# Splitting the transpose PSUM bank into an fp32 half and an fp16 half, and reordering the per-tile steps of TensorE, ScalarE and VectorE around it

A Trainium2 kernel in raw Bass, reviewed for correctness before it was run.

## The reference

~~~python
import numpy as np
import jax
import jax.numpy as jnp
def _softmax(x, axis=-1):
    return jax.nn.softmax(x, axis=axis)
def _gelu(x):
    return jax.nn.gelu(x, approximate=True)
def _silu(x):
    return jax.nn.silu(x)
def _sigmoid(x):
    return jax.nn.sigmoid(x)
def _layernorm(x, axis=-1, eps=1e-05):
    m = jnp.mean(x, axis=axis, keepdims=True)
    v = jnp.var(x, axis=axis, keepdims=True)
    return (x - m) / jnp.sqrt(v + eps)
def _scatter_add(tgt, idx, src, axis=0):
    return tgt.at[idx].add(src)
def _segment_sum(src, seg, n):
    return jax.ops.segment_sum(src, seg, n)
kernel_name = 'mk_prb_d1_jaxref_r4_421ae0'
def setup_inputs(seed: int=0):
    np.random.seed(seed)
    _w = jnp.asarray
    def _L0_attn_setup():
        import jax, jax.numpy as jnp
        import numpy as np
        D_MODEL = 256
        N_HEADS = 16
        HEAD_DIM = D_MODEL // N_HEADS
        BUCKET = 64
        key = jax.random.key(seed)
        k1, k2, k3 = jax.random.split(key, 3)
        B, T = (4, 1024)
        x = jax.random.normal(k1, (B, T, D_MODEL), dtype=jnp.float32)
        W_qkv = jax.random.normal(k2, (3 * D_MODEL, D_MODEL), dtype=jnp.float32) * D_MODEL ** (-0.5)
        W_out = jax.random.normal(k3, (D_MODEL, D_MODEL), dtype=jnp.float32) * D_MODEL ** (-0.5)
        return {'x': x, 'W_qkv': W_qkv, 'W_out': W_out}
    _L0_attn_in = _L0_attn_setup()
    def _L0_ffn_setup():
        import jax, jax.numpy as jnp
        import numpy as np
        BLOCK = 16
        _GRID = jnp.array([0.0, 0.5, 1.0, 1.5, 2.0, 3.0, 4.0, 6.0], dtype=jnp.float32)
        _MID = jnp.array([0.25, 0.75, 1.25, 1.75, 2.5, 3.5, 5.0], dtype=jnp.float32)
        def fp4_quant_dequant(x):
            shape = x.shape
            xb = x.reshape(shape[:-1] + (shape[-1] // BLOCK, BLOCK))
            scale = jnp.max(jnp.abs(xb), axis=-1, keepdims=True) / 6.0
            scale = jnp.maximum(scale, jnp.float32(1e-12))
            xn = xb / scale
            idx = jnp.searchsorted(_MID, jnp.abs(xn))
            q = _GRID[idx] * jnp.sign(xn) * scale
            return q.reshape(shape)
        def fp4_linear(x, w):
            xq = fp4_quant_dequant(x)
            wq = fp4_quant_dequant(w)
            return jnp.einsum('bsk,nk->bsn', xq, wq)
        key = jax.random.key(seed)
        k1, k2, k3, k4 = jax.random.split(key, 4)
        H, I = (256, 704)
        x = jax.random.normal(k1, (4, 1024, H), dtype=jnp.float32)
        w_gate = jax.random.normal(k2, (I, H), dtype=jnp.float32) * 0.02
        w_up = jax.random.normal(k3, (I, H), dtype=jnp.float32) * 0.02
        w_down = jax.random.normal(k4, (H, I), dtype=jnp.float32) * 0.02
        return {'x': x, 'w_gate': w_gate, 'w_up': w_up, 'w_down': w_down}
    _L0_ffn_in = _L0_ffn_setup()
    _d = {'L0_attn_x': _L0_attn_in['x'], 'L0_attn_W_qkv': _L0_attn_in['W_qkv'], 'L0_attn_W_out': _L0_attn_in['W_out'], 'L0_ffn_w_gate': _L0_ffn_in['w_gate'], 'L0_ffn_w_up': _L0_ffn_in['w_up'], 'L0_ffn_w_down': _L0_ffn_in['w_down']}
    _x0 = _d['L0_attn_x']
    _d['L0_attn_x'] = jax.random.normal(jax.random.fold_in(jax.random.key(seed), 1), (8, 2048, 256), dtype=_x0.dtype)
    del _x0
    return _d
def reference(L0_attn_x, L0_attn_W_qkv, L0_attn_W_out, L0_ffn_w_gate, L0_ffn_w_up, L0_ffn_w_down):
    def _L0_attn_ref(x, W_qkv, W_out):
        import jax, jax.numpy as jnp
        import numpy as np
        D_MODEL = 256
        N_HEADS = 16
        HEAD_DIM = D_MODEL // N_HEADS
        BUCKET = 64
        B, T, _ = x.shape
        qkv = x @ W_qkv.T
        qkv = qkv.reshape(B, T, 3 * N_HEADS, HEAD_DIM).transpose(0, 2, 1, 3)
        q, k, v = jnp.split(qkv, 3, axis=1)
        q = jax.nn.softmax(q, axis=-1) * HEAD_DIM ** (-0.5)
        k = jnp.exp(k)
        n = T // BUCKET
        bucket = lambda t: t.reshape(B, N_HEADS, n, BUCKET, HEAD_DIM)
        b_q, b_k, b_v = (bucket(q), bucket(k), bucket(v))
        b_k_sum = jnp.sum(b_k, axis=-2)
        b_k_cumsum = jnp.cumsum(b_k_sum, axis=-2)
        b_k_cumsum = jnp.pad(b_k_cumsum, ((0, 0), (0, 0), (1, 0), (0, 0)))[:, :, :-1]
        context = jnp.einsum('bhnsd,bhnse->bhnde', b_k, b_v)
        context = jnp.cumsum(context, axis=-3)
        context = jnp.pad(context, ((0, 0), (0, 0), (1, 0), (0, 0), (0, 0)))[:, :, :-1]
        den = jnp.einsum('bhnsd,bhnd->bhns', b_q, b_k_cumsum)
        D_inv = 1.0 / jnp.maximum(den, 1e-06)
        attn = jnp.einsum('bhnsd,bhnde,bhns->bhnse', b_q, context, D_inv)
        xo = attn.reshape(B, N_HEADS, T, HEAD_DIM)
        xo = xo.transpose(0, 2, 1, 3).reshape(B, T, D_MODEL)
        return xo @ W_out.T
    def _L0_ffn_ref(x, w_gate, w_up, w_down):
        import jax, jax.numpy as jnp
        import numpy as np
        BLOCK = 16
        _GRID = jnp.array([0.0, 0.5, 1.0, 1.5, 2.0, 3.0, 4.0, 6.0], dtype=jnp.float32)
        _MID = jnp.array([0.25, 0.75, 1.25, 1.75, 2.5, 3.5, 5.0], dtype=jnp.float32)
        def fp4_quant_dequant(x):
            shape = x.shape
            xb = x.reshape(shape[:-1] + (shape[-1] // BLOCK, BLOCK))
            scale = jnp.max(jnp.abs(xb), axis=-1, keepdims=True) / 6.0
            scale = jnp.maximum(scale, jnp.float32(1e-12))
            xn = xb / scale
            idx = jnp.searchsorted(_MID, jnp.abs(xn))
            q = _GRID[idx] * jnp.sign(xn) * scale
            return q.reshape(shape)
        def fp4_linear(x, w):
            xq = fp4_quant_dequant(x)
            wq = fp4_quant_dequant(w)
            return jnp.einsum('bsk,nk->bsn', xq, wq)
        gate = fp4_linear(x, w_gate)
        y = fp4_linear(x, w_up)
        h = jax.nn.silu(gate) * y
        return fp4_linear(h, w_down)
    x = L0_attn_x
    xn = _layernorm(x, axis=-1)
    x = x + _L0_attn_ref(xn, L0_attn_W_qkv, L0_attn_W_out) + _L0_ffn_ref(xn, L0_ffn_w_gate, L0_ffn_w_up, L0_ffn_w_down)
    return x
_drawn_inputs = setup_inputs
def setup_inputs(seed=0):
    import zlib
    import numpy as np
    out = dict(_drawn_inputs(seed))
    spreads = {}
    factors = {}
    for name, (base, spread) in spreads.items():
        noise = np.random.default_rng([zlib.crc32(name.encode()), seed]).standard_normal(out[name].shape)
        drawn = base * np.exp(spread * noise) if base else spread * noise
        out[name] = jnp.asarray(drawn.astype(out[name].dtype))
    for name, factor in factors.items():
        out[name] = (out[name] * factor).astype(out[name].dtype)
    return out
~~~

## The kernel before

This version passed the check below.

Parts that the change does not touch are left out, as marked.

~~~python
import concourse.bass as bass
from concourse import mybir
from contextlib import ExitStack
def linear_attention_fp4_ffn_block(nc, x, wqkv_t, wout_t, wgate, wup, wdown, out):
    fp32, fp16, bf16, i32, u16 = mybir.dt.float32, mybir.dt.float16, mybir.dt.bfloat16, mybir.dt.int32, mybir.dt.uint16
    ALU = mybir.AluOpType
    ACT = mybir.ActivationFunctionType
    AX = mybir.AxisListType
    ABSMAX = bass.bass_isa.ReduceOp.absmax
    P = 128
    NTOK, D = x.shape
    NT = NTOK // P
    NP = NT // 2
    HEADS, HD = 16, 16
    BUCKET = 64
    SEQ = 2048
    SEQ_TILES = SEQ // BUCKET
    KC = D // P
    HG = 2
    HH = HEADS // (2 * HG)
    VW = HH * HD
    CW = VW + HH
    SW = CW + HH
    F = wgate.shape[0]
    FH = F // 2
    BL = 16
    XB, FB = D // BL, F // BL
    HT = 2 * F // P
    FC = F // P
    FR = F - FC * P
    WR = 8
    WP = F // WR
    XS = 2.0 ** 11
    EPS = 1e-5
    SIX = 1.0 / 6.0
    TINY = 1e-12
    MSQ = float((0.185 * 2.0 ** 22) ** 0.5)
    MROUND = 563.0 * 8192.0 + 4096.0
    SIX_TIE = SIX * (1.0 + 2.5 * 2.0 ** -23)
    TIE = 1.0 - 2.0 ** -22
    UNTIE = 1.0 - 2.5 * 2.0 ** -23
    GRID16 = 1.5 * 2.0 ** 32
    XCH = 8
    STORE_LAG = 4
    MATRICES = (("gate", WP, WR * D), ("up", WP, WR * D), ("down", P, KC * F))
    ctx = ExitStack()
    with ctx:
        def sb(name, shape, dt=fp32):
            return ctx.enter_context(nc.sbuf_tensor(name, shape, dt))
        def pb(name):
            return ctx.enter_context(nc.psum_tensor(name, [P, 512], fp32))
        def sem(name):
            return ctx.enter_context(nc.semaphore(name))
# ... lines 54 to 57 left out
        raw_down = sb("raw_down", [P, KC, F])
        w_qkv = sb("w_qkv", [P, 2, KC, 3 * D], fp16)
        w_out = sb("w_out", [P, 2, KC, D], fp16)
        w_gate = sb("w_gate", [P, 2, KC, F], fp16)
        w_up = sb("w_up", [P, 2, KC, F], fp16)
        w_down_cat = sb("w_down_cat", [P, HT, D], fp16)
        w_down_lo = sb("w_down_lo", [P, FC + 1, D], fp16)
        mat_val = [w[:, :, :].rearrange("p c n -> p (c n)") for w in (raw_gate, raw_up, raw_down)]
        mat_mid = [sb(f"{name}_mid", [rows, width]) for name, rows, width in MATRICES]
        mat_mag = [sb(f"{name}_mag", [rows, width], bf16) for name, rows, width in MATRICES]
        q_rows = sb("q_rows", [P, 2, 2, WR * D], fp16)
        q_flat = q_rows[:, :, :, :].rearrange("p m s k -> p (m s k)")
        q_cols = sb("q_cols", [P, KC, 3 * F], fp16)
        wblk = sb("wblk", [P, 3, 4, WR * XB])
        amax = sb("amax", [P, 5])
# ... lines 73 to 81 left out
        ident32 = sb("ident32", [P, P])
        ident16 = sb("ident16", [P, P], fp16)
        minus16 = sb("minus16", [P, P], fp16)
        mask = sb("mask", [P, 2, CW])
        zeros16 = sb("zeros16", [P, 2 * HG * CW], fp16)
        neg_half = sb("neg_half", [P, 1])
        var_mul = sb("var_mul", [P, 1])
# ... lines 89 to 97 left out
        xn = sb("xn", [P, 2, D])
        xnt = sb("xnt", [P, 2, 2, D], fp16)
        qmax = sb("qmax", [P, 2, HEADS])
        qsh = sb("qsh", [P, 2, D])
# ... lines 102 to 104 left out
        vaug = sb("vaug", [P, 2, HG, 2, 2, CW])
        snap = sb("snap", [P, HG, 2, 2, SW])
        dz = sb("dz", [P, 2 * HG, 2 * HH])
        dmx = sb("dmx", [P, 2 * HG, HH])
        drec = sb("drec", [P, 2 * HG, HH])
        att = sb("att", [P, 2, D])
        att_t = sb("att_t", [P, 2, 2, D], fp16)
        xblk = sb("xblk", [P, 3, XB])
        xs_hi = sb("xs_hi", [P, 2 * XB], bf16)
        xs_lo = sb("xs_lo", [P, 2 * XB], fp16)
        xv = sb("xv", [P, D])
        xw = sb("xw", [P, D], u16)
        xu = sb("xu", [P, D], fp16)
        xq = sb("xq", [P, D], u16)
        xq_s = sb("xq_s", [P, 2, 2, D], fp16)
        xqt = sb("xqt", [P, 2, 2, D], fp16)
        th = sb("th", [P, 2, FH])
        ga = sb("ga", [P, 2, FH])
        h = sb("h", [P, 2, F])
        hblk = sb("hblk", [P, 3, FB])
        hrow = sb("hrow", [P, 3, 1])
        hs_hi = sb("hs_hi", [P, 2 * FB], bf16)
        hs_lo = sb("hs_lo", [P, 2 * FB], fp16)
        c_row = sb("c_row", [P, 2, 1])
        hv = sb("hv", [P, F])
        hw = sb("hw", [P, F], u16)
        hu = sb("hu", [P, F], fp16)
        hq = sb("hq", [P, F], u16)
        hq_s = q_flat[:, 0:4 * F].rearrange("p (t k) -> p t k", t=2)
        hqt = q_flat[:, 4 * F:4 * F + 2 * HT * P].rearrange("p (t m k) -> p t m k", t=2, k=P)
        osum = sb("osum", [P, 2, D])
        unit = [[pb("unit0a"), pb("unit0b")], [pb("unit1a"), pb("unit1b")]]
        ctxp = pb("ctxp")
        nump = pb("nump")
        outp = pb("outp")
        trp = pb("trp")
        prep_banks = [nump, outp, *unit[1]]
        tr32 = trp[:, 0:2 * P]
        tr16 = trp[:, 0:2 * P].bitcast(fp16)
        attp, downp = outp[:, 0:D], outp[:, D:2 * D]
        w_in = [sem(f"{name}_in") for name in ("gate", "up", "down", "qkv", "out")]
        x_in = sem("x_in")
        x_out = sem("x_out")
        pool_zero = sem("pool_zero")
        consts = sem("consts")
        minus_ready = sem("minus_ready")
        w_max = sem("w_max")
        factors = sem("factors")
        mat_step = [sem(f"{name}_step") for name, _, _ in MATRICES]
        mat_magic = [sem(f"{name}_magic") for name, _, _ in MATRICES]
        mat_hi = [sem(f"{name}_hi") for name, _, _ in MATRICES]
        mat_lo = [sem(f"{name}_lo") for name, _, _ in MATRICES]
        proj_hi = sem("proj_hi")
        proj_lo = sem("proj_lo")
        prep_tr = sem("prep_tr")
        prep_ev = sem("prep_ev")
        mean_done = sem("mean_done")
        squares_done = sem("squares_done")
        rstd_step = sem("rstd_step")
        xn_done = sem("xn_done")
        xnt_tr = sem("xnt_tr")
        xnt_split = sem("xnt_split")
        xnt_less = sem("xnt_less")
        qkv_done = sem("qkv_done")
        q_max = sem("q_max")
        q_shift = sem("q_shift")
        q_exp = sem("q_exp")
        kv_done = sem("kv_done")
        qt_tr = sem("qt_tr")
        qt_done = sem("qt_done")
        ctx_done = sem("ctx_done")
        snap_done = sem("snap_done")
        num_done = sem("num_done")
        att_step = sem("att_step")
        att_tr = sem("att_tr")
        att_split = sem("att_split")
        att_less = sem("att_less")
        xq_step = sem("xq_step")
        xq_round = sem("xq_round")
        xq_tr = sem("xq_tr")
        xqt_done = sem("xqt_done")
        gu_done = sem("gu_done")
        tanh_done = sem("tanh_done")
# ... lines 188 to 190 left out
        hq_tr = sem("hq_tr")
        hqt_done = sem("hqt_done")
        c_row_done = sem("c_row_done")
        proj_done = sem("proj_done")
# ... lines 195 to 214 left out
        def _(sp):
# ... lines 216 to 225 left out
            SP_N = SEQ_TILES // 2
# ... lines 227 to 260 left out
        def _(pool):
# ... lines 262 to 268 left out
            pool.wait_ge(pool_zero, 7)
            nc.gpsimd.affine_select(out=ident32[:, :], in_=ident32[:, :], compare_op=ALU.not_equal, fill=1.0,
                                    base=0, pattern=[[-1, P]], channel_multiplier=1).then_inc(pool_zero, 1)
            for i, (cols, pat) in enumerate(((mask[:, :, 0:VW].rearrange("p f (h e) -> p f h e", e=HD), [[-VW, 2], [-HD, HH], [0, HD]]),
                                             (mask[:, :, VW:CW], [[-VW, 2], [-HD, HH]]))):
                nc.gpsimd.affine_select(out=cols, in_=cols, compare_op=ALU.is_ge, fill=0.0, base=0,
                                        pattern=pat, channel_multiplier=1).then_inc(pool_zero, 1)
                pool.wait_ge(pool_zero, 9 + 2 * i)
                nc.gpsimd.affine_select(out=cols, in_=cols, compare_op=ALU.is_ge, fill=0.0, base=HD - 1,
                                        pattern=[[-step, n] for step, n in pat], channel_multiplier=-1).then_inc(pool_zero, 1)
            pool.wait_ge(pool_zero, 12)
# ... lines 280 to 308 left out
            def step(n, d):
                k, par, odd = 2 * n + d, d, 1 - d
                rstd_of(k + 4, par)
            step(-2, 0)
# ... lines 313 to 335 left out
        def _(act):
# ... lines 337 to 343 left out
            def copy_rows(m):
                for part in range(2):
                    for c in range(KC):
                        i = m * 4 + part * 2 + c
                        act.wait_ge(prep_tr, i + 1)
                        src = prep_banks[i % 4][:, :].bitcast(fp16)[:, 0:F]
                        nc.scalar.activation((w_gate, w_up)[m][:, part, c, :].rearrange("k (p r) -> k r p", r=WR),
                                             src.rearrange("k (r p) -> k r p", r=WR), ACT.Copy).then_inc(prep_ev, 1)
# ... lines 352 to 385 left out
            def normalise(n, d):
                if not is_tile(2 * n + d):
                    return
                nc.scalar.activation(xn[:, d % 2, :], xring[:, (n + d // 2) % XCH, d % 2, :], ACT.Identity,
                                     bias=shift[:, d % 2, :], scale=rstd[:, d % 2, :]).then_inc(xn_done, 1)
            def split_xnt(t, par, part):
                if not is_tile(t):
                    return
                act.wait_ge((xnt_tr, xnt_less)[part], after(t))
                if part == 0 and begun(t - 2):
                    act.wait_ge(qkv_done, after(t - 2))
                nc.scalar.activation(xnt[:, par, part, :], tr32, ACT.Copy).then_inc(xnt_split, 1)
            def exp_k(t, par):
                if not is_tile(t):
# ... lines 400 to 409 left out
            def exp_q(t, par):
# ... lines 411 to 415 left out
                nc.scalar.activation(qexp[:, par, :], qsh[:, par, :], ACT.Exp, scale=c_q[:, :]).then_inc(q_exp, 1)
            def copy_qt(t, par):
                if not is_tile(t):
                    return
                act.wait_ge(qt_tr, after(t))
                if begun(t - 2):
                    act.wait_ge(num_done, after(t - 2))
                nc.scalar.activation(qt[:, par, :], tr32, ACT.Copy).then_inc(qt_done, 1)
            def split_att(t, par, part):
                if not is_tile(t):
                    return
                act.wait_ge((att_tr, att_less)[part], after(t))
                if part == 0 and begun(t - 2):
                    act.wait_ge(proj_done, after(t - 2))
                nc.scalar.activation(att_t[:, par, part, :], tr32, ACT.Copy).then_inc(att_split, 1)
            def copy_xqt(t, par):
                if not is_tile(t):
                    return
                act.wait_ge(xq_tr, after(t))
                if begun(t - 2):
                    act.wait_ge(gu_done, after(t - 2, 2))
                nc.scalar.activation(xqt[:, par, :, :], tr16.rearrange("p (s k) -> p s k", s=2), ACT.Copy)\
                    .then_inc(xqt_done, 1)
            def tanh_gate(t, half, par):
                if not is_tile(t):
                    return
                act.wait_ge(gu_done, after(t, 2, half + 1))
                if begun(t - 1):
                    act.wait_ge(ga_done, after(t - 1, 2, half + 1))
                nc.scalar.activation(th[:, half, :], unit[(par + half) % 2][0][:, 0:FH], ACT.Tanh, scale=c_g[:, :])\
                    .then_inc(tanh_done, 1)
            def copy_hqt(t, par, fill):
                if not is_tile(t):
                    return
                m0, m1 = 4 * fill, min(4 * fill + 4, HT)
                act.wait_ge(hq_tr, after(t, 3, fill + 1))
                if begun(t - 2):
                    act.wait_ge(proj_done, after(t - 2))
                nc.scalar.activation(hqt[:, par, m0:m1, :], tr16[:, 0:(m1 - m0) * P]
                                     .rearrange("p (m k) -> p m k", k=P), ACT.Copy).then_inc(hqt_done, 1)
            def step(n, d):
                k, par, odd = 2 * n + d, d, 1 - d
                copy_hqt(k - 2, par, 0)
                split_att(k - 1, odd, 0)
                exp_k(k + 1, odd)
                split_att(k - 1, odd, 1)
                copy_hqt(k - 2, par, 1)
                copy_hqt(k - 2, par, 2)
                exp_q(k + 1, odd)
                tanh_gate(k, 0, par)
                split_xnt(k + 2, par, 0)
                normalise_waits(k + 3)
                mean_waits(n, d + 4)
                tanh_gate(k, 1, par)
                split_xnt(k + 2, par, 1)
                copy_qt(k + 1, odd)
                normalise(n, d + 3)
                mean_of(n, d + 4)
                squares_wait(k + 4)
                copy_xqt(k + 1, odd)
                squares_of(n, d + 4)
            magic_w(0)
            magic_w(1)
            step(-2, 0)
            step(-2, 1)
            for n, (w, dst) in enumerate(((raw_qkv, w_qkv), (raw_out, w_out))):
                act.wait_ge(factors, 8)
                nc.scalar.activation(dst[:, 0, :, :], w[:, :, :], ACT.Copy, scale=wscale[:, n:n + 1]).then_inc(proj_hi, 1)
                nc.scalar.activation(w[:, :, :], w[:, :, :], ACT.Copy, scale=wscale[:, n:n + 1]).then_inc(proj_hi, 1)
            step(-1, 0)
            high_rows(0)
            magic_w(2)
            copy_rows(0)
            high_rows(1)
            act.wait_ge(factors, 11)
            step(-1, 1)
            copy_rows(1)
            for i, (dst, parts) in enumerate(((w_down_cat[:, 0:4, :], P), (w_down_cat[:, 4:8, :], P),
                                              (w_down_cat[:, 8:11, :], P), (w_down_lo[:, 0:4, :], P),
                                              (w_down_lo[:, 4:5, :], P), (w_down_lo[0:FR, 5:6, :], FR))):
                act.wait_ge(prep_tr, 8 + i + 1)
                src = prep_banks[i % 4][:, :].bitcast(fp16)[0:parts, 0:dst.shape[1] * D]
                nc.scalar.activation(dst, src.rearrange("k (m n) -> k m n", n=D), ACT.Copy).then_inc(prep_ev, 1)
            for n in range(0, 2):
                for d in range(2):
                    step(n, d)
            with act.Fori(2, NP - 2) as n:
                for d in range(2):
                    step(n, d)
            for n in range(NP - 2, NP + 2):
                for d in range(2):
                    step(n, d)
        @block.vector
        def _(dve):
            def each(m, ap):
                return ap.rearrange("p (r j b) -> p r j b", j=BL, b=(XB, XB, FB)[m])
            def per_block(m, i):
                _, rows, width = MATRICES[m]
# ... lines 514 to 718 left out
            def scale_h(t, par, part):
# ... lines 720 to 723 left out
                if begun(t - 2):
                    dve.wait_ge(hq_tr, after(t - 2, 3))
                nc.vector.tensor_tensor(rows(hq_s[:, par, part * F:(part + 1) * F]), rows(hq[:, :].bitcast(fp16)),
                                        over_pairs((hs_hi, hs_lo)[part][:, :]), ALU.mult).then_inc(hq_step, 1)
            def scale_x(t, par):
                if not is_tile(t):
                    return
                rows = lambda ap: ap.rearrange("p (o c) -> p o c", c=2 * XB)
                dve.wait_ge(xq_round, after(t, 3))
                dve.wait_ge(xq_step, after(t, 8, 5))
                if begun(t - 2):
                    dve.wait_ge(xq_tr, after(t - 2))
                nc.vector.tensor_tensor(rows(xq_s[:, par, 0, :]), rows(xq[:, :].bitcast(fp16)), over_pairs(xs_hi[:, :]), ALU.mult)\
                    .then_inc(xq_step, 1)
                nc.vector.tensor_tensor(rows(xq_s[:, par, 1, :]), rows(xq[:, :].bitcast(fp16)), over_pairs(xs_lo[:, :]), ALU.mult)\
                    .then_inc(xq_step, 1)
            def row_factor(t, par):
                if not is_tile(t):
                    return
                dve.wait_ge(hq_step, after(t, 14, 7))
                nc.vector.scalar_tensor_tensor(hs_lo[:, :].rearrange("p (b i) -> p b i", i=2), twice(hblk[:, 1, :]), hrow[:, 2, :],
                                               hs_hi[:, :].rearrange("p (b i) -> p b i", i=2), ALU.mult,
                                               ALU.subtract).then_inc(hq_step, 1)
                if begun(t - 2):
                    dve.wait_ge(o_step, after(t - 2, 2))
                nc.vector.tensor_scalar(c_row[:, par, :], hrow[:, 1, :], c_d[:, :], None, ALU.mult)\
                    .then_inc(c_row_done, 1)
            def add_up(n, d, part):
                t = 2 * n + d
                if not is_tile(t):
                    return
                here = xring[:, (n + d // 2) % XCH, d % 2, :]
                if part == 0:
                    dve.wait_ge(proj_done, after(t))
                    if begun(t - 2):
                        dve.wait_ge(o_step, after(t - 2, 2))
                    nc.vector.scalar_tensor_tensor(osum[:, d % 2, :], attp, c_o[:, :], here, ALU.mult, ALU.add)\
                        .then_inc(o_step, 1)
                else:
                    dve.wait_ge(o_step, after(t, 2, 1))
                    dve.wait_ge(c_row_done, after(t))
                    nc.vector.scalar_tensor_tensor(here, downp, c_row[:, d % 2, :], osum[:, d % 2, :], ALU.mult,
                                                   ALU.add).then_inc(o_step, 1)
            def step(n, d):
                k, par, odd = 2 * n + d, d, 1 - d
                block_max_x(k + 2, par)
                scale_x(k + 1, odd)
                block_max_h(k - 1, odd)
                block_scales(k - 1, odd, k + 2, par)
                max_q(k + 1, odd)
                over_scales_h(k - 1, odd)
                shift_q(k + 1, odd)
                add_up(n, d - 3, 0)
                round_h(k - 1, 0)
                over_scales_x(k + 2, par)
                round_h(k - 1, 1)
                add_up(n, d - 3, 1)
                round_h(k - 1, 2)
                gate_h(k, 0, par)
                row_factor(k - 1, odd)
                round_x(k + 2, 0)
                times_up(k, 0, par)
                round_x(k + 2, 1)
                attention(k, par, 0)
                scale_h(k - 1, odd, 0)
                scale_h(k - 1, odd, 1)
                round_x(k + 2, 2)
                attention(k, par, 1)
                snapshot(k + 1)
                attention(k, par, 2)
                gate_h(k, 1, par)
                attention(k, par, 3)
                times_up(k, 1, par)
            nc.vector.memset(amax[:, :], 0.0).then_inc(w_max, 1)
            block_max_w(0)
            block_max_w(1)
            for i in range(3):
                scales_w(0, i)
                scales_w(1, i)
            over_scales_w(0)
            over_scales_w(1)
            dve.wait_ge(w_max, 1)
            dve.wait_ge(w_in[3], 16)
            nc.vector.tensor_reduce(amax[:, 0:1], raw_qkv[:, :, :].rearrange("p c n -> p (c n)"), AX.X, ALU.max,
                                    apply_absolute_value=True).then_inc(w_max, 1)
# ... lines 809 to 846 left out
            dve.wait_ge(mat_step[2], 9)
            down = [mat_mid[2][:, c * F:(c + 1) * F].rearrange("p (o i b) -> p o b i", i=2, b=FB) for c in range(KC)]
            cols = lambda c, i: q_cols[:, c, i * F:(i + 1) * F].rearrange("p (o b i) -> p o b i", i=2, b=FB)
            for i in range(2):
                for c in range(KC):
                    nc.vector.tensor_copy(cols(c, i), down[c]).then_inc(mat_hi[2], 1)
            dve.wait_ge(mat_hi[2], KC)
            for c in range(KC):
                nc.vector.tensor_tensor(cols(c, 2), down[c], cols(c, 0), ALU.subtract).then_inc(mat_lo[2], 1)
            dve.wait_ge(factors, 11)
            for n in range(0, 2):
                for d in range(2):
                    step(n, d)
            with dve.Fori(2, NP - 2) as n:
                for d in range(2):
                    step(n, d)
            for n in range(NP - 2, NP + 2):
                for d in range(2):
                    step(n, d)
        @block.tensor
        def _(pe):
            pe.wait_ge(consts, 7)
            pe.wait_ge(minus_ready, 1)
            def clear_context():
                nc.tensor.matmul(ctxp[:, 0:2 * HG * CW], zeros16[:, 0:P], zeros16[:, :], start=True, stop=True,
                                 skip_group_check=True).then_inc(ctx_done, 1)
            def three_passes(outs, stat_hi, stat_lo, hi, lo, first, last):
                for o, m in zip(outs, hi):
                    nc.tensor.matmul(o, stat_hi, m, start=first, stop=False)
                for o, m in zip(outs, lo):
                    nc.tensor.matmul(o, stat_hi, m, start=False, stop=False)
                for o, m in zip(outs, hi):
                    end = nc.tensor.matmul(o, stat_lo, m, start=False, stop=last)
                return end
            def transpose_xn(t, par):
                if not is_tile(t):
                    return
                pe.wait_ge(xn_done, after(t))
                if begun(t - 4):
                    pe.wait_ge(hqt_done, after(t - 4, 3))
                elif t > 0:
                    pe.wait_ge(xnt_split, after(t - 1, 2))
                    pe.wait_ge(xqt_done, after(t - 2))
                    pe.wait_ge(att_split, after(t - 3, 2))
                for c in range(KC):
                    last = nc.tensor.matmul(tr32[:, c * P:(c + 1) * P], xn[:, par, c * P:(c + 1) * P], ident32[:, :],
                                            start=(c == 0), stop=False, is_transpose=True, skip_group_check=True)
                last.then_inc(xnt_tr, 1)
            def less_xn(t, par):
                if not is_tile(t):
                    return
                pe.wait_ge(xnt_split, after(t, 2, 1))
                nc.tensor.matmul(tr32, minus16[:, :], xnt[:, par, 0, :], start=False, stop=True, skip_group_check=True)\
                    .then_inc(xnt_less, 1)
            def project_qkv(t, par):
                if not is_tile(t):
                    return
                pe.wait_ge(xnt_split, after(t, 2))
                if begun(t - 2):
                    pe.wait_ge(h_done, after(t - 2, 2, 1))
                outs = (unit[par][0][:, :], unit[par][1][:, 0:D])
                for c in range(KC):
                    hi, lo = ((w_qkv[:, s, c, D:3 * D], w_qkv[:, s, c, 0:D]) for s in range(2))
                    last = three_passes(outs, xnt[:, par, 0, c * P:(c + 1) * P], xnt[:, par, 1, c * P:(c + 1) * P],
                                        hi, lo, c == 0, c == KC - 1)
                last.then_inc(qkv_done, 1)
            def transpose_q(t, par):
                if not is_tile(t):
                    return
                pe.wait_ge(q_exp, after(t))
                pe.wait_ge(xnt_split, after(t + 1, 2))
                if begun(t - 3):
                    pe.wait_ge(hqt_done, after(t - 3, 3))
                for c in range(KC):
                    last = nc.tensor.transpose(tr32[:, c * P:(c + 1) * P], qexp[:, par, c * P:(c + 1) * P],
                                               ident32[:, :])
                last.then_inc(qt_tr, 1)
            def bucket(t, par, clears):
                if not is_tile(t):
                    return
                pe.wait_ge(snap_done, after(t))
                pe.wait_ge(qt_done, after(t))
                if begun(t - 1):
                    pe.wait_ge(att_step, after(t - 1, 4))
                for g in range(HG):
                    for s in range(2):
                        rows = slice(s * BUCKET, (s + 1) * BUCKET)
                        last = nc.tensor.matmul(nump[rows, g * 2 * SW:(g + 1) * 2 * SW],
                                                qt[:, par, g * P + s * BUCKET:g * P + (s + 1) * BUCKET],
                                                snap[:, g, s, :, :].rearrange("p f c -> p (f c)"), start=True, stop=True)
                last.then_inc(num_done, 1)
                if clears:
                    clear_context()
                    return
                pe.wait_ge(kv_done, after(t, 3))
                for g in range(HG):
                    for f in range(2):
                        last = nc.tensor.matmul(ctxp[f * VW:(f + 1) * VW, g * 2 * CW:(g + 1) * 2 * CW],
                                                kexp[:, par, g * P + f * VW:g * P + (f + 1) * VW],
                                                vaug[:, par, g, f, :, :].rearrange("p s c -> p (s c)"),
                                                start=False, stop=False, skip_group_check=True)
                last.then_inc(ctx_done, 1)
            def transpose_att(t, par):
                if not is_tile(t):
                    return
                pe.wait_ge(att_step, after(t, 4))
                if begun(t - 1):
                    pe.wait_ge(hqt_done, after(t - 1, 3, 1))
                pe.wait_ge(xqt_done, after(t + 1))
                for c in range(KC):
                    last = nc.tensor.matmul(tr32[:, c * P:(c + 1) * P], att[:, par, c * P:(c + 1) * P], ident32[:, :],
                                            start=(c == 0), stop=False, is_transpose=True, skip_group_check=True)
                last.then_inc(att_tr, 1)
            def less_att(t, par):
                if not is_tile(t):
                    return
                pe.wait_ge(att_split, after(t, 2, 1))
                nc.tensor.matmul(tr32, minus16[:, :], att_t[:, par, 0, :], start=False, stop=True, skip_group_check=True)\
                    .then_inc(att_less, 1)
            def transpose_xq(t, par):
                if not is_tile(t):
                    return
                pe.wait_ge(xq_step, after(t, 8))
                pe.wait_ge(qt_done, after(t))
                for i in range(2 * KC):
                    last = nc.tensor.transpose(tr16[:, i * P:(i + 1) * P],
                                               xq_s[:, par, i // KC, (i % KC) * P:(i % KC + 1) * P], ident16[:, :])
                last.then_inc(xq_tr, 1)
            def gate_up(t, half, par, chunks=range(KC)):
                if not is_tile(t):
                    return
                gate, up = unit[(par + half) % 2]
                pe.wait_ge(xqt_done, after(t))
                if half == 0:
                    if begun(t - 1) and 0 in chunks:
                        pe.wait_ge(h_done, after(t - 1, 2))
                elif 0 in chunks:
                    pe.wait_ge(q_shift, after(t + 1))
                    pe.wait_ge(kv_done, after(t + 1, 3))
                cols = slice(half * FH, (half + 1) * FH)
                for c in chunks:
                    hi, lo = ((w_gate[:, s, c, cols], w_up[:, s, c, cols]) for s in range(2))
                    last = three_passes((gate[:, 0:FH], up[:, 0:FH]), xqt[:, par, 0, c * P:(c + 1) * P],
                                        xqt[:, par, 1, c * P:(c + 1) * P], hi, lo, c == 0, c == KC - 1)
                if KC - 1 in chunks:
                    last.then_inc(gu_done, 1)
            def transpose_h(t, par, fill):
                if not is_tile(t):
                    return
                pe.wait_ge(hq_step, after(t, 14))
                if fill == 0:
                    pe.wait_ge(xqt_done, after(t + 2))
                    if begun(t - 1):
                        pe.wait_ge(hqt_done, after(t - 1, 3))
                else:
                    pe.wait_ge(hqt_done, after(t, 3, fill))
                if fill == 1:
                    pe.wait_ge(att_split, after(t + 1, 2))
                for i, m in enumerate(range(4 * fill, min(4 * fill + 4, HT))):
                    last = nc.tensor.transpose(tr16[:, i * P:(i + 1) * P], hq_s[:, par, m * P:(m + 1) * P],
                                               ident16[:, :])
                last.then_inc(hq_tr, 1)
            def project_att(t, par):
                if not is_tile(t):
                    return
                pe.wait_ge(att_split, after(t, 2))
                if begun(t - 1):
                    pe.wait_ge(o_step, after(t - 1, 2))
                for c in range(KC):
                    three_passes((attp,), att_t[:, par, 0, c * P:(c + 1) * P], att_t[:, par, 1, c * P:(c + 1) * P],
                                 (w_out[:, 0, c, :],), (w_out[:, 1, c, :],), c == 0, c == KC - 1)
            def project_h(t, par):
                if not is_tile(t):
                    return
                pe.wait_ge(hqt_done, after(t, 3))
                for m in range(HT):
                    nc.tensor.matmul(downp, hqt[:, par, m, :], w_down_cat[:, m, :], start=(m == 0), stop=False)
                    if m < FC:
                        nc.tensor.matmul(downp, hqt[:, par, m, :], w_down_lo[:, m, :], start=False, stop=False)
                nc.tensor.matmul(downp, hqt[0:FR, par, FC, :], w_down_lo[0:FR, FC, :], start=False, stop=True)\
                    .then_inc(proj_done, 1)
            def step(n, d, ends=False):
                k, par, odd = 2 * n + d, d, 1 - d
                transpose_h(k - 2, par, 0)
                project_qkv(k + 1, odd)
                transpose_att(k - 1, odd)
                bucket(k, par, ends)
                less_att(k - 1, odd)
                gate_up(k, 0, par, (0,))
                transpose_h(k - 2, par, 1)
                gate_up(k, 0, par, (1,))
                transpose_h(k - 2, par, 2)
                gate_up(k, 1, par, (0,))
                transpose_xn(k + 2, par)
                gate_up(k, 1, par, (1,))
                less_xn(k + 2, par)
                transpose_q(k + 1, odd)
                project_att(k - 2, par)
                transpose_xq(k + 1, odd)
                project_h(k - 2, par)
            clear_context()
            step(-2, 0)
            step(-2, 1)
            step(-1, 0)
            for n in range(2):
                if n == 1:
                    pe.wait_ge(proj_lo, 1)
                    step(-1, 1)
                for part in range(2):
                    pe.wait_ge((mat_hi, mat_lo)[part][n], 1)
                    for c in range(KC):
                        i = n * 4 + part * 2 + c
                        if i > 3:
                            pe.wait_ge(prep_ev, i - 3)
                        bank = prep_banks[i % 4][:, :].bitcast(fp16)
                        for r in range(WR):
                            last = nc.tensor.transpose(bank[:, r * WP:(r + 1) * WP],
                                                       q_rows[0:WP, n, part, r * D + c * P:r * D + (c + 1) * P],
                                                       ident16[0:WP, 0:WP])
                        last.then_inc(prep_tr, 1)
            pe.wait_ge(mat_hi[2], 2 * KC)
            lo0 = 2 * F
            for i, starts in enumerate(([m * P for m in range(0, 4)], [m * P for m in range(4, 8)],
                                        [m * P for m in range(8, 11)], [lo0 + m * P for m in range(0, 4)],
                                        [lo0 + 4 * P], [lo0 + 5 * P])):
                if i == 3:
                    pe.wait_ge(mat_lo[2], KC)
                pe.wait_ge(prep_ev, 8 + i - 3)
                bank = prep_banks[i % 4][:, :].bitcast(fp16)
                width = min(P, 3 * F - starts[0])
                for m, at in enumerate(starts):
                    for c in range(KC):
                        last = nc.tensor.transpose(bank[0:width, m * D + c * P:m * D + (c + 1) * P],
                                                   q_cols[:, c, at:at + width], ident16[:, :])
                last.then_inc(prep_tr, 1)
            pe.wait_ge(proj_lo, 2)
            pe.wait_ge(prep_ev, 14)
# ... lines 1084 to 1099 left out
def kernel(L0_attn_x, L0_attn_W_qkv, L0_attn_W_out, L0_ffn_w_gate, L0_ffn_w_up, L0_ffn_w_down):
# ... lines 1101 to 1103 left out
    B, T, D = L0_attn_x.shape
    BL = 16
# ... lines 1106 to 1120 left out
    args = [nc.dram_tensor(name, a.shape, mybir.dt.float32, kind="ExternalInput").ap() for name, a in arrays.items()]
    out = nc.dram_tensor("out", (B * T, D), mybir.dt.float32, kind="ExternalOutput").ap()
# ... lines 1123 to 1126 left out
~~~

## The change

The fp32 transposes (normalised x, q, attention) keep columns 0 to 255 of `trp`. The fp16 transposes (quantised x and h) move to columns 256 to 511, so the two kinds no longer overwrite each other. With separate storage, `transpose_xq`, `transpose_att` and the three `transpose_h` fills are interleaved more tightly with the matmuls. ScalarE's copies are reordered to match, and the semaphore waits are rewritten for the new order. The aim is less time in which TensorE waits for the transpose area to be evacuated.

~~~diff
--- before.py
+++ after.py
@@ -139,9 +139,9 @@
         outp = pb("outp")
         trp = pb("trp")
         prep_banks = [nump, outp, *unit[1]]
         tr32 = trp[:, 0:2 * P]
-        tr16 = trp[:, 0:2 * P].bitcast(fp16)
+        tr16 = trp[:, 2 * P:4 * P].bitcast(fp16)
         attp, downp = outp[:, 0:D], outp[:, D:2 * D]
         w_in = [sem(f"{name}_in") for name in ("gate", "up", "down", "qkv", "out")]
         x_in = sem("x_in")
         x_out = sem("x_out")
@@ -454,26 +454,26 @@
                 nc.scalar.activation(hqt[:, par, m0:m1, :], tr16[:, 0:(m1 - m0) * P]
                                      .rearrange("p (m k) -> p m k", k=P), ACT.Copy).then_inc(hqt_done, 1)
             def step(n, d):
                 k, par, odd = 2 * n + d, d, 1 - d
-                copy_hqt(k - 2, par, 0)
                 split_att(k - 1, odd, 0)
+                copy_xqt(k + 1, odd)
                 exp_k(k + 1, odd)
                 split_att(k - 1, odd, 1)
-                copy_hqt(k - 2, par, 1)
-                copy_hqt(k - 2, par, 2)
+                copy_hqt(k - 2, par, 0)
                 exp_q(k + 1, odd)
                 tanh_gate(k, 0, par)
                 split_xnt(k + 2, par, 0)
+                copy_hqt(k - 2, par, 1)
+                split_xnt(k + 2, par, 1)
                 normalise_waits(k + 3)
                 mean_waits(n, d + 4)
+                copy_hqt(k - 2, par, 2)
                 tanh_gate(k, 1, par)
-                split_xnt(k + 2, par, 1)
-                copy_qt(k + 1, odd)
                 normalise(n, d + 3)
                 mean_of(n, d + 4)
                 squares_wait(k + 4)
-                copy_xqt(k + 1, odd)
+                copy_qt(k + 1, odd)
                 squares_of(n, d + 4)
             magic_w(0)
             magic_w(1)
             step(-2, 0)
@@ -765,10 +765,10 @@
                     nc.vector.scalar_tensor_tensor(here, downp, c_row[:, d % 2, :], osum[:, d % 2, :], ALU.mult,
                                                    ALU.add).then_inc(o_step, 1)
             def step(n, d):
                 k, par, odd = 2 * n + d, d, 1 - d
+                scale_x(k + 1, odd)
                 block_max_x(k + 2, par)
-                scale_x(k + 1, odd)
                 block_max_h(k - 1, odd)
                 block_scales(k - 1, odd, k + 2, par)
                 max_q(k + 1, odd)
                 over_scales_h(k - 1, odd)
@@ -881,13 +881,10 @@
             def transpose_xn(t, par):
                 if not is_tile(t):
                     return
                 pe.wait_ge(xn_done, after(t))
-                if begun(t - 4):
-                    pe.wait_ge(hqt_done, after(t - 4, 3))
-                elif t > 0:
-                    pe.wait_ge(xnt_split, after(t - 1, 2))
-                    pe.wait_ge(xqt_done, after(t - 2))
+                if not begun(t - 4):
+                    pe.wait_ge(xqt_done, after(t - 1))
                     pe.wait_ge(att_split, after(t - 3, 2))
                 for c in range(KC):
                     last = nc.tensor.matmul(tr32[:, c * P:(c + 1) * P], xn[:, par, c * P:(c + 1) * P], ident32[:, :],
                                             start=(c == 0), stop=False, is_transpose=True, skip_group_check=True)
@@ -895,8 +892,10 @@
             def less_xn(t, par):
                 if not is_tile(t):
                     return
                 pe.wait_ge(xnt_split, after(t, 2, 1))
+                if begun(t - 4):
+                    pe.wait_ge(hqt_done, after(t - 4, 3, 2))
                 nc.tensor.matmul(tr32, minus16[:, :], xnt[:, par, 0, :], start=False, stop=True, skip_group_check=True)\
                     .then_inc(xnt_less, 1)
             def project_qkv(t, par):
                 if not is_tile(t):
@@ -949,26 +948,26 @@
             def transpose_att(t, par):
                 if not is_tile(t):
                     return
                 pe.wait_ge(att_step, after(t, 4))
-                if begun(t - 1):
-                    pe.wait_ge(hqt_done, after(t - 1, 3, 1))
-                pe.wait_ge(xqt_done, after(t + 1))
+                pe.wait_ge(qt_done, after(t + 1))
                 for c in range(KC):
                     last = nc.tensor.matmul(tr32[:, c * P:(c + 1) * P], att[:, par, c * P:(c + 1) * P], ident32[:, :],
                                             start=(c == 0), stop=False, is_transpose=True, skip_group_check=True)
                 last.then_inc(att_tr, 1)
             def less_att(t, par):
                 if not is_tile(t):
                     return
                 pe.wait_ge(att_split, after(t, 2, 1))
+                pe.wait_ge(xqt_done, after(t + 2))
                 nc.tensor.matmul(tr32, minus16[:, :], att_t[:, par, 0, :], start=False, stop=True, skip_group_check=True)\
                     .then_inc(att_less, 1)
             def transpose_xq(t, par):
                 if not is_tile(t):
                     return
                 pe.wait_ge(xq_step, after(t, 8))
-                pe.wait_ge(qt_done, after(t))
+                if begun(t - 1):
+                    pe.wait_ge(qt_done, after(t - 1))
                 for i in range(2 * KC):
                     last = nc.tensor.transpose(tr16[:, i * P:(i + 1) * P],
                                                xq_s[:, par, i // KC, (i % KC) * P:(i % KC + 1) * P], ident16[:, :])
                 last.then_inc(xq_tr, 1)
@@ -994,15 +993,16 @@
                 if not is_tile(t):
                     return
                 pe.wait_ge(hq_step, after(t, 14))
                 if fill == 0:
-                    pe.wait_ge(xqt_done, after(t + 2))
-                    if begun(t - 1):
-                        pe.wait_ge(hqt_done, after(t - 1, 3))
+                    pe.wait_ge(att_split, after(t + 1, 2, 1))
+                    pe.wait_ge(xqt_done, after(t + 3))
                 else:
                     pe.wait_ge(hqt_done, after(t, 3, fill))
                 if fill == 1:
                     pe.wait_ge(att_split, after(t + 1, 2))
+                if fill == 2:
+                    pe.wait_ge(xnt_split, after(t + 4, 2, 1))
                 for i, m in enumerate(range(4 * fill, min(4 * fill + 4, HT))):
                     last = nc.tensor.transpose(tr16[:, i * P:(i + 1) * P], hq_s[:, par, m * P:(m + 1) * P],
                                                ident16[:, :])
                 last.then_inc(hq_tr, 1)
@@ -1026,24 +1026,23 @@
                 nc.tensor.matmul(downp, hqt[0:FR, par, FC, :], w_down_lo[0:FR, FC, :], start=False, stop=True)\
                     .then_inc(proj_done, 1)
             def step(n, d, ends=False):
                 k, par, odd = 2 * n + d, d, 1 - d
-                transpose_h(k - 2, par, 0)
                 project_qkv(k + 1, odd)
+                transpose_xq(k + 1, odd)
                 transpose_att(k - 1, odd)
                 bucket(k, par, ends)
                 less_att(k - 1, odd)
-                gate_up(k, 0, par, (0,))
+                transpose_h(k - 2, par, 0)
+                gate_up(k, 0, par)
                 transpose_h(k - 2, par, 1)
-                gate_up(k, 0, par, (1,))
+                transpose_xn(k + 2, par)
+                gate_up(k, 1, par, (0,))
+                less_xn(k + 2, par)
                 transpose_h(k - 2, par, 2)
-                gate_up(k, 1, par, (0,))
-                transpose_xn(k + 2, par)
                 gate_up(k, 1, par, (1,))
-                less_xn(k + 2, par)
                 transpose_q(k + 1, odd)
                 project_att(k - 2, par)
-                transpose_xq(k + 1, odd)
                 project_h(k - 2, par)
             clear_context()
             step(-2, 0)
             step(-2, 1)
~~~

## The check

The check is the build for the chip, then a run in the instruction-level simulator with its race detector on. The run must end, and the outputs must be finite and agree with the reference within bounds. The ways it can end:

A. it passes
B. a data race: two accesses to the same memory (SBUF, PSUM or DRAM) that nothing orders, a PSUM bank conflict among them
C. a semaphore race: a wait that different increments can meet, or an increment or clear that is not ordered with a wait and can change what the wait sees
D. deadlock or hang: instructions wait on each other for ever, whether the build finds the cycle, the simulator stops, or the run times out
E. NaN or inf turns up in an output or on the way
F. wrong values: finite, but they differ from the reference by more than the check allows
G. a read of memory that was never written or still holds another tile's data, or an access out of bounds
H. the build refuses the kernel: no space, an operand or instruction that the hardware rules do not allow, or a check of the builder such as low-precision accumulation
I. the chip stops the program with an error

## The review, before the run

**Bank layout.** `trp` is `[P, 512]` fp32, one 2 KiB bank. `tr32` is bytes 0 to 1023 and `tr16` is bytes 1024 to 2047, so they share no bytes but do share the bank. The Trainium skill's PSUM page says a TensorE write and a ScalarE read in one bank and quadrant collide even at disjoint columns. Every TensorE write to either half must therefore be ordered with every ScalarE read of either half.

**Written bits.** An fp16 transpose clears the bits of the whole bank. One placed between `transpose_att` and `less_att`, or between `transpose_xn` and `less_xn`, would turn the subtraction into an overwrite. In the new `step`, only `bucket` (`nump`, `ctxp`) and `gate_up` (`unit`) stand between those pairs. Safe.

**Bank order, step k.**
- `transpose_xq(k+1)` waits for `qt_done` of k, the last read of step k-1. The reads of `copy_hqt(k-3, par, 2)` are covered because `project_h` waited for all three. Safe.
- `transpose_att(k-1)` follows at once. `copy_xqt` comes after `split_att(k-1, odd, 0)` on ScalarE, and that waits for `att_tr`. Safe.
- `less_att(k-1)` waits for the first `att_split` and `xqt_done` of k+1. Both earlier reads are finished. Safe.
- `transpose_h(k-2, par, 0)` comes directly after `less_att`. Its waits are `hq_step`, `att_split, after(t + 1, 2, 1)` and `xqt_done, after(t + 3)`. With t = k-2 the last two are what `less_att` already waited for.
- `split_att(k-1, odd, 1)` starts on `att_less`, which `less_att` increments. It reads `tr32` and only then raises `att_split` to 2(k-1)+2. The transpose asks for 2(k-1)+1, so TensorE may write `tr16` during that read. `hq_step` for tile k-2 comes from VectorE's step k-1 and does not depend on this split. Nothing orders the pair.
- `transpose_h(k-2, par, 1)` waits for `att_split, after(t + 1, 2)` and the first `hqt_done`. `transpose_xn` follows. `copy_hqt(.., 1)` sits behind `split_xnt(.., 0)`, which waits for `xnt_tr`. Safe.
- `less_xn(k+2)` waits for the first `xnt_split` and the second `hqt_done`. Safe.
- `transpose_h(k-2, par, 2)` repeats the first hole. It asks for `xnt_split, after(t + 4, 2, 1)`, while `split_xnt(k+2, par, 1)` starts on `xnt_less` and reads `tr32`.
- `transpose_q(k+1)` waits for both `xnt_split` and all three `hqt_done`. Safe.

The new waits in `less_att` on `xqt_done` and in `less_xn` on `hqt_done` protect no bytes; they only keep the bank exclusive. The two fp16 fills behind them break that same rule. With concrete numbers, at k=4 `transpose_h(2, 0, 0)` needs `att_split` >= 7, and the second split of tile 3 raises it to 8 only after its read.

**Deadlock.** `copy_xqt(k+1)` now stands early on ScalarE. It needs `transpose_xq(k+1)`, which needs `scale_x(k+1)`, now first in VectorE's step, so there is no cycle. `copy_hqt` fills 0, 1 and 2 follow the TensorE order. In the prologue, `transpose_xn(t < 4)` waits for `xqt_done` of t-1, produced in the same step. The tail relies on `after` clamping past the last tile, as the old `after(t + 2)` on `xqt_done` did. In the dynamic loop k+2 is at most NT-1, so no clamp is needed there.

**SBUF reuse.** `xqt`, `hqt`, `att_t`, `xnt` and `qt` keep their waits on `gu_done`, `proj_done`, `qkv_done` and `num_done`. Swapping `scale_x` and `block_max_x` touches different buffers in the visible code; any count kept by the hidden `block_max_x` would then follow tile order.

**Shapes and numerics.** `tr16` still has 512 fp16 columns, enough for four 128-wide transposes, and 4-byte aligned. The arithmetic is unchanged.

Least trusted: the `att_split` and `xnt_split` waits in `transpose_h`, fills 0 and 2. A pass would require a detector that ignores bank sharing at disjoint columns.

A 20%, B 70%, C 2%, D 4%, E 0.5%, F 2%, G 0.5%, H 0.5%, I 0.5%.

Forecast: B.

## The result

The version failed with a data race.

~~~text
PsumBankConflict: PSUM bank conflict (core 0): Activation READ(trp) and the earlier PE WRITE(trp) both use PSUM bank 7, partitions 0-31, and nothing orders them: the earlier instruction is PE instruction #263 and engine Activation is only synchronized with PE instructions through #259. Two engines may not access one 2048-byte PSUM bank within the same 32-partition quadrant at the same time, reads included and whether or not their bytes overlap (here partitions 0-127 on PE and 0-127 on Activation): the bank is one single-ported RAM per partition and the hardware does not arbitrate. On trn2 the NEFF runs to completion and NRT reports TRAINIUM_NC_ERROR_TYPE_PSUM_COLLISION (NRT_EXEC_COMPLETED_WITH_ERR, code 1004), a colliding read can return corrupted data and a colliding Activation or DVE write is mostly dropped; measured for every pairing of a PE write, an Activation read or write and a DVE read or write in one block, clean across quadrants and across banks. Order the two with a semaphore wait, or put them on different banks. (neuron-cc's scheduler fences such pairs, in a pass concourse does not run; Tile serializes the accesses to each PSUM bank.)
Prior Instruction I-2827 :  PE Matmult out=[dt.float16@trp_set+896:[[1024, 128], [1, 128]]] in=[dt.float16@ident16_set:[[128, 128], [1, 128]], dt.float16@q_rows_set+384:[[8192, 128], [1, 128]]] start_tensor_calc=True stop_tensor_calc=True is_transpose=True tile_size=(128, 128) tile_position=(0, 0)  update:S[hq_tr]++1
Current Instruction I-794 : ACT Activation wait:S[att_less]>=2 out=[dt.float16@att_t_set+768:[[1024, 128], [1, 256]]] in=[dt.float32@trp_set:[[512, 128], [1, 256]], 0, 1, 0] func=ActivationFunctionType.Copy  update:S[att_split]++1
~~~

## The repair

A later version passed the same check. Against the failing version:

~~~diff
--- before.py
+++ after.py
@@ -452,28 +452,28 @@
                 if begun(t - 2):
                     act.wait_ge(proj_done, after(t - 2))
                 nc.scalar.activation(hqt[:, par, m0:m1, :], tr16[:, 0:(m1 - m0) * P]
                                      .rearrange("p (m k) -> p m k", k=P), ACT.Copy).then_inc(hqt_done, 1)
             def step(n, d):
                 k, par, odd = 2 * n + d, d, 1 - d
                 split_att(k - 1, odd, 0)
                 copy_xqt(k + 1, odd)
                 exp_k(k + 1, odd)
+                copy_hqt(k - 2, par, 0)
                 split_att(k - 1, odd, 1)
-                copy_hqt(k - 2, par, 0)
                 exp_q(k + 1, odd)
                 tanh_gate(k, 0, par)
                 split_xnt(k + 2, par, 0)
                 copy_hqt(k - 2, par, 1)
-                split_xnt(k + 2, par, 1)
+                copy_hqt(k - 2, par, 2)
                 normalise_waits(k + 3)
                 mean_waits(n, d + 4)
-                copy_hqt(k - 2, par, 2)
+                split_xnt(k + 2, par, 1)
                 tanh_gate(k, 1, par)
                 normalise(n, d + 3)
                 mean_of(n, d + 4)
                 squares_wait(k + 4)
                 copy_qt(k + 1, odd)
                 squares_of(n, d + 4)
             magic_w(0)
             magic_w(1)
             step(-2, 0)
~~~

## Which parts matter

Each of these was run through the same check:

- only the part of the repair at lines 461 to 462 (from `split_att(k - 1, odd, 1)`) of the failing version: failed with a data race, as before
- only the part of the repair at lines 467 to 470 (from `split_xnt(k + 2, par, 1)`) of the failing version: failed with a data race, as before

## Why

**The fault.** `tr32` and the new `tr16` are two halves of one PSUM bank, `trp`. Every TensorE write to either half must therefore be ordered with every ScalarE read of either half. Two pairs are not.

**First pair.** TensorE runs `less_att(k - 1, odd)` and then `transpose_h(k - 2, par, 0)`. That transpose waits for `pe.wait_ge(att_split, after(t + 1, 2, 1))`, which is only the first split of tile k-1. ScalarE runs `split_att(k - 1, odd, 1)` before `copy_hqt(k - 2, par, 0)`. The split starts on `att_less`, so it knows about TensorE only as far as `less_att`. The transpose does not wait for the split's read, and the read does not wait for the transpose.

**How the message comes about.**
- The ScalarE instruction waits for `att_less` >= 2. `att_less` rises once per tile, so this is the second tile, t = 1, in step k = 2.
- Its output is `att_t_set+768`, which is 512 + 256: slot 1, part 1.
- The TensorE write is at fp16 offset 896, which is 512 + 3 * 128: the fourth transpose into `tr16`. Its input is `q_rows_set+384`, which is slot 0, m = 3.
- So it is the last transpose of fill 0 for tile 0, in the same step. It carries the `hq_tr` increment.
- The gap from #259 to #263 fits `less_att` followed by the fill's four transposes.
- Step k = 1 has no such pair, because its h tile would be -1.

**Second pair.** After `less_xn(k + 2, par)`, TensorE runs `transpose_h(k - 2, par, 2)`, which waits for `xnt_split, after(t + 4, 2, 1)`, again only the first split. ScalarE's `split_xnt(k + 2, par, 1)` starts on `xnt_less`, ahead of `copy_hqt(k - 2, par, 2)`.

**The repair.** It leaves TensorE's waits alone and changes ScalarE's order.
- `copy_hqt(k - 2, par, 0)` now precedes `split_att(k - 1, odd, 1)`. The copy's `act.wait_ge(hq_tr, after(t, 3, fill + 1))` holds ScalarE until fill 0 is written, so the split's read comes after it. The next write to the bank, `transpose_h` fill 1, waits for both splits and for the first `hqt_done`.
- `copy_hqt(k - 2, par, 2)` now precedes `split_xnt(k + 2, par, 1)`. The next write, `transpose_q`, waits for both `xnt_split` counts and all three `hqt_done` counts.

This is a cure. The finished sum in `tr32` stays put while the fill writes the other half. A cleared written-bit does no harm, because `less_att` or `less_xn` has already added and no later matmul accumulates onto that result.

**Which lines matter.** Each part alone still failed with a data race, so both reorderings are needed. That agrees with two independent pairs. The ordering described above does not rest on the places of `normalise_waits` and `mean_waits` relative to the moved lines; their bodies are not printed and their places were not run apart.

**Not settled.** The messages of the two partial runs are not printed, so it is read from the code that the first partial run fails at the second pair. With the failing version's ScalarE order kept, asking for the full count in the two `transpose_h` waits, `after(t + 1, 2)` and `after(t + 4, 2)`, should also order the pairs (not run). Read from the code, doing so on top of the repair would deadlock, because the moved copy waits for the fill and the fill would wait for the split behind that copy.

## On a chip

Yes, it could do harm wherever the two accesses overlap in time: the run could end with status 1004, and ScalarE could read corrupted values into the low parts of `att_t` and `xnt`. This rests on the Trainium skill's PSUM page, which reports a TensorE write against a ScalarE read in one bank and quadrant raising the collision error on trn2 even at disjoint columns, and on the tool message; no chip run is shown. How often they would overlap depends on timing that nothing here shows.

## The review in hindsight

The forecast was right, in letter and in place. The deciding step was to treat the bank, not the bytes, as the thing to be ordered, and then to compare what `transpose_h` fill 0 waits for with what wakes the second split: "The transpose asks for 2(k-1)+1, so TensorE may write `tr16` during that read." The same comparison found the second pair at fill 2, and the two partial runs bear out that both had to be dealt with.

As least trusted, the review named only the TensorE side of the two pairs: "Least trusted: the `att_split` and `xnt_split` waits in `transpose_h`". That was right for the failing version's ScalarE order, in which those waits are too weak, but it is not the only place to mend. The repair leaves those waits untouched and moves two ScalarE copies ahead of the second splits. The first-split thresholds are consistent with that ScalarE order. The review had already used this kind of ordering when it cleared `copy_xqt`, which comes after a split that waits for `att_tr`. It did not mention that `copy_hqt`, with its wait on `hq_tr`, could do the same for the second splits if it stood ahead of them. The worked example at k=4 was valid, but the first trip where both tiles exist is k=2.

## What to carry to other kernels

When a change splits one PSUM bank into two areas, order every write and read by bank: disjoint columns do not make two engines independent, as the message says. For each write, list the other engines' accesses to that bank and find a wait on one side or the other that orders each pair. When a wait asks for a partial count, check that the reading engine has a wait on the write itself ahead of the remaining read; here moving two `copy_hqt` calls, with their waits on `hq_tr`, ahead of the second splits supplied that order, and each move alone still raced.
